# A change to a kernel

A Trainium2 kernel in raw Bass. Each change is traced through the code before it is run; then its result is given, and at the end why.

## The inputs

From the reference program:

~~~python
kernel_name = 'mk_decoder_preln_d1_seqx_r4_8a4c88'
~~~

The reference program's inputs, by name, type and shape:

~~~text
x: float32 [4, 1024, 256]
ctx_1024: float32 [4, 154, 256]
L0_attn_W_in: float32 [256, 1024]
L0_attn_conv_w: float32 [512, 4]
L0_attn_conv_b: float32 [512]
L0_attn_W_x: float32 [512, 32]
L0_attn_W_dt: float32 [512, 512]
L0_attn_b_dt: float32 [512]
L0_attn_A_log: float32 [512, 16]
L0_attn_D: float32 [512]
L0_attn_W_out: float32 [512, 256]
L0_xattn_hW: float32 [256, 256]
L0_xattn_hb: float32 [256]
L0_xattn_cW: float32 [256, 256]
L0_xattn_cb: float32 [256]
L0_xattn_qW: float32 [256, 256]
L0_xattn_qb: float32 [256]
L0_xattn_kW: float32 [256, 256]
L0_xattn_kb: float32 [256]
L0_xattn_vW: float32 [256, 256]
L0_xattn_vb: float32 [256]
L0_xattn_oW: float32 [256, 256]
L0_xattn_ob: float32 [256]
L0_ffn_norm_weight: float32 [256]
L0_ffn_gate_weight: bfloat16 [8, 256]
L0_ffn_gate_bias: bfloat16 [8]
L0_ffn_mlp1_weight: bfloat16 [8, 512, 256]
L0_ffn_mlp1_bias: bfloat16 [8, 512]
L0_ffn_mlp2_weight: bfloat16 [8, 256, 256]
L0_ffn_mlp2_bias: bfloat16 [8, 256]
~~~

## The kernel

This version passes the check below. Parts that the changes do not touch are left out, as marked.

~~~python
from contextlib import ExitStack
import concourse.bass as bass
from concourse import mybir
F32 = mybir.dt.float32
BF16 = mybir.dt.bfloat16
U32 = mybir.dt.uint32
ACT = mybir.ActivationFunctionType
ALU = mybir.AluOpType
AX_X = mybir.AxisListType.X
P = 128
HALF = 512
EPS = 1e-5
# ... lines 13 to 15 left out
def decoder_layer(nc, t, out):
    B, S, D = t["x"].shape
    DI = t["W_dt"].shape[0]
    N = t["A_log"].shape[1]
    KTAPS = t["conv_w"].shape[1]
    PAD = KTAPS - 1
    E = t["gate_wT"].shape[1]
    I = t["mlp2_wT"].shape[1]
    LK = t["ctxT"].shape[1] // B
    DK, CT, TT = D // P, DI // P, S // P
    NH = S // HALF
    TH = TT // NH
    KEYS = LK // 2
    ALLK = B * LK
# ... lines 30 to 32 left out
    kqd = nc.dram_tensor("kq_rows", (B * P, DK * LK), F32, kind="Internal").ap()
    vod = nc.dram_tensor("vo_rows", (B * KEYS, 2 * D), F32, kind="Internal").ap()
    k_rowd = nc.dram_tensor("key_bias_rows", (B, LK), F32, kind="Internal").ap()
# ... lines 36 to 39 left out
    with ExitStack() as ctx:
# ... lines 41 to 58 left out
        kq = sb("kq", [P, DK, LK])
        vo = sb("vo", [KEYS, 2, D])
        w_qo = sb("w_qo", [P, DK, D])
        rows = sb("rows", [64, S])
# ... lines 63 to 70 left out
        nfT = sb("nfT", [P, DK, S], BF16)
# ... lines 72 to 74 left out
        b_bc = sb("b_bc", [P, NH, HALF])
# ... lines 76 to 79 left out
        xc16 = sb("xc16", [P, TT, D], BF16)
        work = sb("work", [P, 10240])
        wbc = sb("wbc", [P, 2, HALF])
        res = sb("res", [P, TH, D])
        mix = sb("mix", [P, TH * D], BF16)
# ... lines 85 to 104 left out
        TANH_AT = 8192
        NORM_AT = TANH_AT - 8 * TT
# ... lines 107 to 116 left out
        def small(*shape):
# ... lines 118 to 122 left out
            return work[:, o[0] - n:o[0]].rearrange(
                f"p ({' '.join(names)}) -> p {' '.join(names)}", **dict(zip(names[:-1], shape)))
        lg16 = small(TT, E // 2).bitcast(BF16)
        lg, m8, i8f, comb = (small(TT, E) for _ in range(4))
        i8 = small(TT, 8).bitcast(U32)
# ... lines 128 to 155 stand in the diff
        GATE_BANK, LINEAR_BANK = 4, 5
        EVICTED = 2
        SUMMED = TT - EVICTED
        def decay_in(d, alone):
            bank = HT_BANKS + (d % 2) * 2 if alone else HT_BANKS
            return ps[:, bank:bank + 2, :].rearrange("p a t -> p (a t)")
        w_first = sem("w_first")
        w_early = sem("w_early")
        w_fold = sem("w_fold")
        w_late = sem("w_late")
        passed = sem("passed")
        consts = sem("consts")
# ... lines 168 to 171 left out
        fold_kept = sem("fold_kept")
        fold_stored = sem("fold_stored")
        kv_loaded = sem("kv_loaded")
# ... lines 175 to 194 left out
        dve_freed = sem("dve_freed")
# ... lines 196 to 200 left out
        soft_ready = sem("soft_ready")
# ... lines 202 to 243 left out
        steps = [("S", d, c) for c in halves for d in range(CT)]
# ... lines 245 to 267 left out
        class Phase:
# ... lines 269 to 279 left out
            def wait_mm(self, eng, job):
                eng.wait_ge(mm_ready, self.before[0] + self.jobs.index(job) + 1)
            def wait_taken(self, eng, job):
                by_dve = job in self.taken[1]
                eng.wait_ge(dve_freed if by_dve else act_freed,
                            self.before[1 + by_dve] + self.taken[by_dve].index(job) + 1)
            def wait_bank(self, eng, job):
                i = self.jobs.index(job)
                same = [n for n in range(i) if self.banks[n] == self.banks[i]]
                if same:
                    self.wait_taken(eng, self.jobs[same[-1]])
# ... lines 291 to 296 left out
        def phase_between(b):
            if isinstance(b, int) and b == 0:
                return Phase(None, 0, False, True, [0, 0, 0])
            before = [n + (b - 1) * m for n, m in zip(total_a, total_both)]
            if isinstance(b, int):
                return Phase(b - 1, None, True, False, before)
            return Phase(b - 1, b, True, True, before)
# ... lines 304 to 319 stand in the diff
            return b * N + hf * (N // 2) + it * 2 + par
        ITS = N // 4
# ... lines 322 to 324 left out
        def turns(eng, body):
            for hf in range(2):
                for par in range(2):
                    body(hf, 0, par, par == 0)
# ... lines 329 to 334 stand in the diff
            phases(phase_between(0))
            loop(0, None)
            with eng.Fori(1, B) as b:
                phases(phase_between(b))
                loop(b, b - 1)
            phases(phase_between(B))
            loop(None, B - 1)
        @block.sync
        def _(sp):
# ... lines 344 to 354 left out
            for dst, name in ((w_x, "W_x"), (w_dt, "W_dt"), (w_out, "W_out")):
                sp.dma_start(dst[:, :, :], t[name].rearrange("(k p) n -> p k n", p=P)).then_inc(w_early, 16)
            sp.dma_start(a_log.rearrange("p (k n) -> p k n", n=N),
                         t["A_log"].rearrange("(k p) n -> p k n", p=P)).then_inc(w_early, 16)
            sp.dma_start(w2_raw.rearrange("p (e k f) -> p e k f", e=E, k=2),
                         t["mlp2_wT"].rearrange("e (k p) f -> p e k f", p=P)).then_inc(w_late, 16)
            sp.dma_start(w1[:, :].rearrange("p (e k f) -> p e k f", e=E, k=DK),
                         t["mlp1_wT"].rearrange("e (k p) f -> p e k f", p=P)).then_inc(w_late, 16)
            sp.dma_start(bias1_raw[:, :], t["mlp1_bT"]).then_inc(w_late, 16)
            sp.dma_start(bias2_raw[32:32 + E, :], t["mlp2_b"]).then_inc(w_late, 16)
            sp.dma_start(gate_w[:, :, :], t["gate_wT"].rearrange("(k p) e -> p k e", p=P)).then_inc(w_late, 16)
            sp.dma_start(gate_b[:, :, :], t["gate_b"].partition_broadcast(P)).then_inc(w_late, 16)
# ... lines 367 to 379 stand in the diff
                    wait_apart(sp, dbu_ready, (r + 1) * (N * CT) + DBU_CREDIT)
# ... lines 381 to 386 stand in the diff
                    ph.wait_mm(sp, ("Y", CT - 1, NH - 1))
                    sp.sem_inc(passed, 1)
                    load_x(b, xn_a, x_in)
                if r is not None:
                    ph.wait_taken(sp, ("V", TT - 1, 0))
# ... lines 392 to 402 stand in the diff
                    wait_apart(sp, x2_stored, r * 16 + 16)
                    ph.wait_taken(sp, ("CT", 0, NH - 1))
                    sp.dma_start(combd[bass.ds(r * E, E), :], rows[32:32 + E, :]).then_inc(comb_stored, 16)
# ... lines 406 to 408 left out
            def loop(b, bp):
# ... lines 410 to 414 left out
                def store_out(hf):
                    wait_apart(sp, out_ready, bp * 2 + hf + 1)
                    sp.dma_start(out_rows[bass.ds(bp * S + hf * HALF, HALF), :].rearrange("(a p) d -> p a d", p=P),
                                 res[:, :, :]).then_inc(out_stored, 16)
                if bp is not None:
                    load_res(0)
                def loads(hf, first, last):
                    with sp.Fori(first, last) as it:
                        for par in range(2):
                            if b is not None:
                                wait_apart(sp, dbu_ready, state(b, hf, it, par) * CT + CT)
# ... lines 426 to 428 left out
                            if bp is not None:
                                wait_apart(sp, aw_ready, state(bp, hf, it, par) - 1 + EX_CREDIT)
# ... lines 431 to 434 left out
                loads(0, 0, ITS)
# ... lines 436 to 438 left out
                loads(1, 2, ITS - 1)
                if bp is not None:
                    load_res(1)
# ... lines 442 to 447 stand in the diff
        @block.gpsimd
        def _(pool):
# ... lines 450 to 452 left out
            for i, value in enumerate((-LIMIT, ALPHA / 2 * LIMIT, 2 * LIMIT)):
                pool.memset(shift[:, i:i + 1], value).then_inc(shift_set, 1)
            pool.memset(ident[:, :], 0.0).then_inc(consts, 1)
            pool.memset(ones, 1.0).then_inc(consts, 1)
            pool.memset(minus_half[:, :], -0.5).then_inc(consts, 1)
            pool.iota(iota[:, 0, :], [[1, E]], base=0, channel_multiplier=0,
                      allow_small_or_imprecise_dtypes=True).then_inc(consts, 1)
            pool.wait_ge(consts, 1)
            pool.affine_select(out=ident[:, :], in_=ident[:, :], compare_op=ALU.not_equal, fill=1.0, base=0,
                               pattern=[[-1, P]], channel_multiplier=1).then_inc(consts, 1)
            pool.wait_ge(consts, 5)
            pool.tensor_copy(ident16[:, :], ident[:, :]).then_inc(consts, 1)
            def norm_scale(n, row, c):
                tiles = slice(c * TH, (c + 1) * TH)
                pool.wait_ge(ve_ready[n], row * NH + c + 1)
                pool.tensor_tensor(rstd[:, tiles], ve[:, tiles], minus_half[:, tiles], ALU.pow
                                   ).then_inc(rstd_ready[n], 1)
            def phases(ph):
                r, b = ph.c_row, ph.a_row
                if r is not None:
                    for c in halves:
                        for d in range(CT // 2):
                            ph.wait_taken(pool, ("Y", d, c))
                            cols = slice(c * HALF, (c + 1) * HALF)
# ... lines 477 to 493 left out
                if b is not None:
                    for job in steps[0:BATCH]:
                        _, d, c = job
                        ph.wait_taken(pool, job)
                        cols = slice(c * HALF, (c + 1) * HALF)
                        pool.tensor_tensor(dtu[:, d, cols], dt[:, d, cols], xc[:, d, cols],
                                           ALU.mult).then_inc(dtu_ready[0], 1)
            def loop(b, bp):
# ... lines 502 to 512 left out
                def body(hf, it, par, first):
                    w = state(b, hf, it, par)
                    pool.wait_ge(b_loaded[par], (b * 2 * ITS + hf * ITS + it) * 16 + 16)
                    if hf == 0 and first:
                        pool.wait_ge(dtu_ready[0], b * BATCH + BATCH)
                    for d in range(CT):
                        if d >= 1 and hf == 0 and first:
                            pool.wait_ge(dtu_ready[1], b * (CT * NH - BATCH) + d)
                        pool.wait_ge(hT_ready, (w - 1) * TT + HT_READY_CREDIT)
                        pool.tensor_tensor(slot(par, d), dtu[:, d, :], b_bcs[par], ALU.mult
                                           ).then_inc(dbu_ready, 1)
                    if not (hf == 0 and first):
                        add_evicted(hf, it, par)
                        if bp is not None:
                            weigh(hf, it, par)
# ... lines 528 to 531 left out
                if bp is not None:
                    weigh(1, ITS, 0)
                add_evicted(1, ITS, 0)
            over_rows(pool, phases, loop)
        @block.scalar
        def _(act):
            act.sem_inc(g_ready, 1)
            act.sem_inc(l_ready, 1)
            for dst, name in ((qwT, "qWT"), (cwT, "cWT"), (kwT, "kWT"), (vwT, "vWT"), (owT, "oWT")):
                act.dma_start(dst, t[name].rearrange("(k p) f -> p k f", p=P)).then_inc(w_fold, 16)
# ... lines 542 to 548 stand in the diff
            act.dma_start(ob_row, t["ob"].rearrange("(a f) -> a f", a=1)).then_inc(w_fold, 16)
            def scale_weights():
                act.wait_ge(w_early, 4 * 16)
                act.activation(a_neg[:, :], a_log, ACT.Exp).then_inc(act_scaled, 1)
                act.wait_ge(act_scaled, 1)
                act.activation(a_neg[:, :], a_neg[:, :], ACT.Copy, scale=-1.0).then_inc(act_scaled, 1)
                act.activation(w_out[:, :, :], w_out[:, :, :], ACT.Copy, scale=0.5).then_inc(act_scaled, 1)
            def keep_folded(first, last_one):
# ... lines 557 to 575 stand in the diff
                        last = act.activation(w_qo[:, k, :], bank[:, 0:D], ACT.Copy)
# ... lines 577 to 583 stand in the diff
                def conv_in(d):
                    for c in halves:
                        ph.wait_mm(act, ("X", d, c))
                        act.activation(xp[:, d % 2, PAD + c * HALF:PAD + (c + 1) * HALF],
                                       ph.bank(("X", d, c)), ACT.Copy).then_inc(act_freed, 1)
# ... lines 589 to 591 left out
                def soft_exps(batch):
                    for i in batch:
                        act.wait_ge(cap_ready, b * CT * NH + i + 1)
                        act.activation(soft[:, i, :], soft[:, i, :], ACT.Exp).then_inc(soft_exp, 1)
                def soft_logs(batch):
                    for i in batch:
                        act.wait_ge(soft_exp, b * CT * NH + i + 1)
# ... lines 599 to 604 left out
                def score_exps(c):
                    act.wait_ge(negm_ready, r * NH + c + 1)
# ... lines 607 to 632 left out
                if r is not None:
# ... lines 634 to 636 left out
                    for c in halves:
                        for job in tiles_of("PT", c):
                            ph.wait_mm(act, job)
                            act.activation(probsT[0:KEYS, job[1], c * HALF:(c + 1) * HALF],
# ... lines 641 to 653 stand in the diff
                                       ).then_inc(act_freed, 1)
                if r is not None:
                    for a in range(TT):
                        act.wait_ge(x16_ready, r * TT + a + 1)
                        act.activation(square[:, a, :], xc16[:, a, :], ACT.Square, accum_out=ssq[:, a:a + 1]
# ... lines 659 to 661 left out
                if r is not None:
                    for _, k, c in both("N"):
                        ph.wait_mm(act, ("N", k, c))
# ... lines 665 to 674 left out
                if r is not None:
                    for c in halves:
                        ph.wait_mm(act, ("CT", 0, c))
                        act.activation(rows[32:32 + E, c * HALF:(c + 1) * HALF], ph.bank(("CT", 0, c))[0:E, :],
                                       ACT.Copy).then_inc(act_freed, 1)
# ... lines 680 to 692 left out
            def loop(b, bp):
# ... lines 694 to 701 left out
                def evict(hf, it, par):
# ... lines 703 to 705 left out
                    for e in range(EVICTED):
                        wait_apart(act, hT_ready, w * TT + (e + 1 + HT_READY_CREDIT))
                        act.activation(evicted[:, e, :], ps[:, e % HT_BANKS, :], ACT.Copy,
                                       scale=c_tok[:, e, bass.ds(n, 1)]).then_inc(evict_ready, 1)
                def gate_chain(hf, it, par, j):
                    s = state(bp, hf, it, par)
                    bank = ps[:, GATE_BANK, :]
                    def relu():
                        wait_apart(act, p1_ready, s * 4 + (j * 2 + 1))
                        act.activation(bank, bank, ACT.Relu, scale=-1.0,
                                       bias=bias1[:, bass.ds(it * 8 + (par * 4 + j), 1)]).then_inc(both_gate, 1)
                    def tanh_neg():
# ... lines 718 to 721 left out
                        act.activation(bank, bank, ACT.Identity, bias=shift[:, 0:1]).then_inc(both_neg, 1)
                    return relu, tanh_neg
                def linear_in(hf, it, par, j):
                    bank = ps[:, LINEAR_BANK, :]
                    wait_apart(act, p1_ready, state(bp, hf, it, par) * 4 + (j * 2 + 2))
                    act.activation(bank, bank, ACT.Relu, scale=-1.0,
                                   bias=bias1[:, bass.ds(it * 8 + (par * 4 + 2 + j), 1)]).then_inc(both_linear, 1)
                def clip(n):
                    bank = ps[:, LINEAR_BANK, :]
                    wait_apart(act, both_linear, n)
# ... lines 732 to 737 stand in the diff
                    decay(hf, it, par, 0)
                    if running:
                        evict(hf, it, par)
                        if bp is not None:
                            clip(s * 2)
                    decay(hf, it, par, 1)
                    if bp is not None:
# ... lines 745 to 756 stand in the diff
                    ex_g, ex_t, ex_l, _ = ex_sets[par]
                    s = state(bp, hf, it, par)
                    n = state(0, hf, it, par)
                    col = it * 8 + par * 4
                    for j in range(2):
# ... lines 762 to 764 left out
                        act.activation(ex_g[:, j, :], ps[:, GATE_BANK, :], ACT.Relu, scale=-1.0,
                                       bias=bias1[:, bass.ds(col + j, 1)]).then_inc(g_ready, 1)
# ... lines 767 to 769 left out
                        act.activation(ex_l[:, j, :], ps[:, LINEAR_BANK, :], ACT.Relu, scale=-1.0,
                                       bias=bias1[:, bass.ds(col + (2 + j), 1)]).then_inc(l_ready, 1)
# ... lines 772 to 774 left out
                if b is None:
                    with act.Fori(0, 2) as hf:
                        for it in range(ITS):
# ... lines 778 to 784 stand in the diff
            over_rows(act, phases, loop)
        @block.vector
        def _(dve):
# ... lines 788 to 820 left out
            def phases(ph):
# ... lines 822 to 842 left out
                def step(i):
                    _, d, c = steps[i]
# ... lines 845 to 873 left out
                if r is not None:
                    for c in halves:
                        cols = slice(c * HALF, (c + 1) * HALF)
# ... lines 877 to 915 left out
                if r is not None:
                    for c in halves if b is not None else (1,):
                        score_max(c)
                    for c in halves:
                        tiles = slice(c * TH, (c + 1) * TH)
                        ph.wait_taken(dve, ("Q", c * TH + TH - 1, 0))
# ... lines 922 to 930 left out
                if r is not None:
# ... lines 932 to 934 left out
                    norm_apply(ph, 2, xt, xc16, x16_ready, 0)
                    norm_stats(ph, 2, xt, 1)
                    norm_apply(ph, 2, xt, xc16, x16_ready, 1)
                    mean_square(0)
                if b is not None:
                    if r is None:
                        dve.wait_ge(w_late, 7 * 16)
                        dve.tensor_scalar(w2[:, :], w2_raw, -0.5, None, ALU.mult).then_inc(dve_scaled, 1)
                        dve.tensor_copy(bias2[32:32 + E, :], bias2_raw[32:32 + E, :]).then_inc(dve_scaled, 1)
# ... lines 944 to 950 stand in the diff
                                    ).then_inc(dve_freed, 1)
                if r is not None:
# ... lines 953 to 960 left out
                if b is not None:
                    for i in range(3, BATCH):
                        cap(i)
                    for i in range(CT * NH):
# ... lines 965 to 967 left out
                        if i >= BATCH:
                            _, d, c = steps[i]
                            cols = slice(c * HALF, (c + 1) * HALF)
                            ph.wait_taken(dve, steps[i])
# ... lines 972 to 974 left out
            def route(ph):
                r = ph.c_row
                ph.wait_mm(dve, ("G", 0, 0))
                dve.tensor_tensor(lg16[:, :, :], ph.bank(("G", 0, 0))[:, 0:TT * E].rearrange("p (a e) -> p a e", e=E),
                                  gate_b[:, :, :].broadcast_to([P, TT, E]), ALU.add).then_inc(dve_freed, 1)
# ... lines 980 to 1003 left out
            def loop(b, bp):
# ... lines 1005 to 1047 left out
                def body(hf, it, par, first):
                    second = hf == 1 and isinstance(it, int) and par == 1
                    running = not (hf == 0 and first)
                    if bp is not None:
                        s = state(bp, hf, it, par)
                    scan(hf, it, par, 0)
                    if running:
                        accumulate(hf, it, par, 2)
                        accumulate(hf, it, par, 3)
                        if bp is not None:
                            linear_product(s - 1, 1 - par, 1)
                    if bp is not None and second:
                        finalize(0, 0)
                        finalize(0, 1)
                    scan(hf, it, par, 1)
                    if running:
                        accumulate(hf, it, par, 4)
                        accumulate(hf, it, par, 5)
                    if bp is not None:
                        gate_product(hf, it, par, 0)
                        if second:
                            finalize(0, 2)
                    scan(hf, it, par, 2)
                    if running:
                        accumulate(hf, it, par, 6)
                    if bp is not None:
                        linear_product(s, par, 0)
                        if second:
                            finalize(0, 3)
                    scan(hf, it, par, 3)
                    if running:
                        accumulate(hf, it, par, 7)
                    if bp is not None:
                        gate_product(hf, it, par, 1)
                        if second:
                            finalize(0, 4)
                def expert_only(hf, it, par, first):
# ... lines 1085 to 1102 left out
                    dve.wait_ge(wbc_loaded[par], (bp * 2 * ITS + hf * ITS + it) * 16 + 16)
# ... lines 1104 to 1111 left out
                else:
                    turns(dve, body)
                    if bp is not None:
                        linear_product(state(bp, 1, ITS, 0) - 1, 1, 1)
                    for a in range(EVICTED, TT):
                        accumulate(1, ITS, 0, a)
                if bp is not None:
                    for part in range(5):
                        finalize(1, part)
            over_rows(dve, phases, loop)
            assert links == {"a": LINKS_A * 2, "c": LINKS_C * 2}
        @block.tensor
# ... lines 1124 to 1153 stand in the diff
                        mm = pe.matmul(dst, left, right, start=(n == 0), stop=(n == len(pairs) - 1))
                    mm.then_inc(fold_ready, 1)
            def product(bank, pairs):
                for n, (left, right) in enumerate(pairs):
                    mm = pe.matmul(bank, left, right, start=(n == 0), stop=(n == len(pairs) - 1))
                return mm
            def transposes(ph, job, src, idn):
                _, k, c = job
# ... lines 1162 to 1166 left out
            def phases(ph):
                r, b = ph.c_row, ph.a_row
                if r is None:
                    pe.wait_ge(consts, 6)
# ... lines 1171 to 1174 left out
                if b is not None:
                    ph.wait_taken(pe, ("B", 0, NH - 1) if r is None else ("CT", 0, NH - 1))
                    ph.wait_taken(pe, steps[5])
            def job_z(ph, r, b, job):
                _, d, c = job
                ph.wait_bank(pe, job)
                if c == 0 and d < HT_BANKS:
                    pe.wait_ge(hT_used, r * (N * SUMMED) + (N * SUMMED - HT_BANKS + d + 1 + HT_CREDIT))
# ... lines 1183 to 1203 left out
            def job_x(ph, r, b, job):
                _, d, c = job
# ... lines 1206 to 1211 left out
            def job_t2(ph, r, b, job):
                pe.wait_ge(xn_c_ready, r * TT + (job[2] + 1) * TH)
                transposes(ph, job, xn_c, ident)
            def job_q(ph, r, b, job):
                a = job[1]
                pe.wait_ge(kv_loaded, r * 48 + 48)
                ph.wait_bank(pe, job)
                ph.wait_taken(pe, ("T2", DK - 1, a // TH))
                dst = ph.bank(job)[:, 0:LK]
                for k in range(DK):
                    pe.matmul(dst, xcT[:, k, a * P:(a + 1) * P], kq[:, k, :], start=(k == 0), stop=False)
                pe.matmul(dst, ones[0:1, :], rows[0:1, 0:LK], start=False, stop=True).then_inc(mm_ready, 1)
            def job_pt(ph, r, b, job):
                _, k, c = job
                pe.wait_ge(probs_ready, r * TT + (c + 1) * TH)
# ... lines 1227 to 1231 left out
            def job_v(ph, r, b, job):
                a = job[1]
                ph.wait_bank(pe, job)
                ph.wait_taken(pe, ("PT", 1, a // TH))
                tok = slice(a * P, (a + 1) * P)
                dst = ph.bank(job)[:, 0:D]
                for k in range(DK):
                    pe.matmul(dst, xcT[:, k, tok], w_qo[:, k, :], start=(k == 0), stop=False)
                for k in range(2):
                    mm = pe.matmul(dst, probsT[0:KEYS, k, tok], vo[:, k, :], start=False, stop=(k == 1))
# ... lines 1242 to 1250 stand in the diff
                pe.wait_ge(xc_ready, b * CT + CT)
                product(ph.bank(job)[0:2 * N, :], [(w_x[:, d, :], xc[:, d, c * HALF:(c + 1) * HALF])
                                                   for d in range(CT)]).then_inc(mm_ready, 1)
            def job_c(ph, r, b, job):
                ph.wait_bank(pe, job)
                ph.wait_taken(pe, ("B", 0, NH - 1))
# ... lines 1257 to 1261 left out
            def job_s(ph, r, b, job):
                _, d, c = job
# ... lines 1264 to 1266 left out
            def job_n(ph, r, b, job):
                _, k, c = job
                pe.wait_ge(nf_ready, r * TT + (c + 1) * TH)
# ... lines 1270 to 1275 left out
            def job_g(ph, r, b, job):
                pe.wait_ge(w_late, 7 * 16)
                ph.wait_bank(pe, job)
                ph.wait_taken(pe, ("N", DK - 1, NH - 1))
# ... lines 1280 to 1304 left out
            def loop(b, bp):
# ... lines 1306 to 1318 left out
                def bias_product(hf):
                    pe.wait_ge(mix_taken, bp * 2 + hf + 1)
                    if b is None and hf == 0:
                        phase_between(B).wait_taken(pe, ("CT", 0, NH - 1))
# ... lines 1323 to 1338 left out
                def down(hf, it, par, tiles):
# ... lines 1340 to 1342 left out
                    elif hf == 1:
                        down_products(s - lag, (par - lag) % 2, (E + par - lag) * 2 * D, tiles)
                def up(hf, it, par, j, g):
                    taken = both_a if g else both_u
                    pe.wait_ge(taken, state(bp, hf, it, par) * 2 + (j + HALF_CREDIT))
                    up_product(hf, it, par, j, g)
                def body(hf, it, par, first):
# ... lines 1350 to 1355 stand in the diff
                        if hf == 0 and first:
# ... lines 1357 to 1365 stand in the diff
                            bias_product(hf)
                        down(hf, it, par, (0,))
                        up(hf, it, par, 1, 1)
                        down(hf, it, par, (1,))
                def expert_only(hf, it, par, first):
                    if not (hf == 0 and first):
# ... lines 1372 to 1374 left out
                    if hf == 0 and first:
                        bias_product(hf)
                    down(hf, it, par, (1,))
                    if hf == 1 and isinstance(it, int) and par == 1:
                        bias_product(hf)
# ... lines 1380 to 1386 stand in the diff
                        down_products(state(bp, 1, ITS - 1, 1) + 1 - back, (2 - back) % 2, (E - back) * 2 * D)
            over_rows(pe, phases, loop)
def kernel(**inputs):
# ... lines 1390 to 1394 left out
    E, I2, D = v[ffn + "mlp1_weight"].shape
# ... lines 1396 to 1418 left out
~~~

## The check

Each version is built for the chip and then run in the instruction-level simulator with its race detector on. The run must end, and the outputs must be finite and agree with the reference within bounds. A version can fail by a data race, a semaphore race, a deadlock, NaN or inf, wrong values, a read of memory that it has not written, or a refusal by the build. The simulator fills memory that was never written with NaN and refuses most reads of bytes that still belong to an earlier tile.

## Change 1, to the kernel above

~~~diff
--- before.py
+++ after.py
@@ -128,28 +128,36 @@
         tw = small(4, TT)
         tden = small(1, TT)[:, 0, :]
         eq = small(2, TT, E)
-        o = [0]
+        spare = nfT[:, :, :].rearrange("p k s -> p (k s)").bitcast(F32).rearrange("p (a d) -> p a d", d=D)
+        spare16 = xc16[:, :, :].rearrange("p a d -> p (a d)").bitcast(F32).rearrange("p (a d) -> p a d", d=D)
+        qwT, cwT = (res[:, i * 2:i * 2 + 2, :] for i in range(2))
+        kwT, vwT = (spare[:, i * 2:i * 2 + 2, :] for i in range(2))
+        owT, wqh = (spare16[:, i * 2:i * 2 + 2, :] for i in range(2))
+        FOLD_AT = 6144
+        hwb = work[:, FOLD_AT:FOLD_AT + DK * (D + 1)].rearrange("p (k f) -> p k f", k=DK)
+        o = [FOLD_AT + DK * (D + 1)]
         def part(n):
             o[0] += n
             return work[:, o[0] - n:o[0]]
-        qwT, cwT = (res[:, i * 2:i * 2 + 2, :] for i in range(2))
-        kwT, vwT = (b_bc[:, i, :].rearrange("p (k f) -> p k f", k=DK) for i in range(2))
-        owT = part(DK * D).rearrange("p (k f) -> p k f", k=DK)
-        hwb = part(DK * (D + 1)).rearrange("p (k f) -> p k f", k=DK)
-        wqh = part(DK * D).rearrange("p (k f) -> p k f", k=DK)
-        ctxT, cT, kT = (part(DK * ALLK).rearrange("p (k f) -> p k f", k=DK) for _ in range(3))
-        vT = ctxT
         fbias = part(4 * DK).rearrange("p (n k) -> p n k", n=4)
         bq = part(DK).rearrange("p (k n) -> p k n", n=1)
-        o_row = part(D)
-        ob_row = part(D)[0:1, :]
         a_log = part(CT * N)
+        assert o[0] <= 6912
+        cT = work[:, 6912:6912 + DK * ALLK].rearrange("p (k f) -> p k f", k=DK)
+        kT = [work[:, 6912 + DK * ALLK:6912 + (DK + 1) * ALLK], wbc[:, :, :].rearrange("p a t -> p (a t)")[:, 0:ALLK]]
+        assert 6912 + (DK + 1) * ALLK <= 9216
+        vT = kT
+        flat_res = res[:, :, :].rearrange("p a d -> p (a d)")
+        flat_kq = kq[:, :, :].rearrange("p k f -> p (k f)")
+        ctxT = [[mix[:, 0:2 * (ALLK // 2)].bitcast(F32), flat_kq],
+                [wbc[:, :, :].rearrange("p a t -> p (a t)")[:, 640:640 + ALLK // 2],
+                 w_qo[:, :, :].rearrange("p k d -> p (k d)")[:, 0:ALLK // 2]]]
+        kq_all = [flat_res[:, i * DK * LK:(i + 1) * DK * LK] for i in range(B - 1)] + [flat_kq]
+        vo_all = [nfT[:, :, :].rearrange("p k s -> p (k s)").bitcast(F32)[0:KEYS, :], work[0:KEYS, 6912:6912 + TH * D]]
+        k_row = rows[0:1, 0:ALLK]
+        o_row, ob_row = (vo[0:1, i, :] for i in range(2))
         bias1_raw = wbc[:, 0, 0:E * 2].bitcast(BF16)
         bias2_raw = wbc[:, 1, 0:D // 2].bitcast(BF16)
-        kq_all = part(DK * ALLK).rearrange("p (b k f) -> p b k f", b=B, k=DK)
-        k_row = part(ALLK)[0:1, :]
-        vo_all = dt[:, :, :].rearrange("p a s -> p (a s)")[0:KEYS, E * D:E * D + 2 * B * D]
-        assert o[0] <= NORM_AT
         w2_raw = dt[:, :, :].rearrange("p a d -> p (a d)")[:, 0:E * D].bitcast(BF16)
         ps = ctx.enter_context(nc.psum_tensor("ps", [P, 8, HALF], F32))
         HT_BANKS = 2
@@ -304,16 +312,18 @@
         def wait_apart(eng, sem, value):
             eng.wait_ge(sem, value)
             eng.sem_inc(passed, 1)
-        FOLD_LOADS = 6 + 1 + 1 + 4
+        FOLD_LOADS = 6 + 4 + 1 + 4
         fold_jobs = ([("WQH", k, 0) for k in range(DK)] + [("c", k, c) for k in range(DK) for c in range(2)] +
                      [("k", k, c) for k in range(DK) for c in range(2)] +
-                     [("v", k, c) for k in range(DK) for c in range(2)] +
                      [("KQ", k, c) for k in range(DK) for c in range(2)] +
-                     [("KROW", 0, c) for c in range(2)] + [("WQO", k, 0) for k in range(DK)] +
+                     [("KROW", 0, c) for c in range(2)] +
+                     [("v", k, c) for k in range(DK) for c in range(2)] + [("WQO", k, 0) for k in range(DK)] +
                      [("OROW", 0, 0)] + [("VO", i, 0) for i in range(2 * B)])
         KCH = ALLK // 2
         assert KCH <= HALF
-        FOLD_BANK = 4 + CT * NH
+        FOLD_BANKS = (6, 7)
+        FOLD_STEP = 2
+        assert FOLD_STEP * N >= len(fold_jobs)
         def fold_at(job):
             return fold_jobs.index(job) + 1
         def state(b, hf, it, par):
@@ -329,6 +339,11 @@
                 with eng.Fori(1, ITS) as it:
                     for par in range(2):
                         body(hf, it, par, False)
+        def turns_apart(body):
+            for hf in range(2):
+                for it in range(ITS):
+                    for par in range(2):
+                        body(hf, it, par, it == 0 and par == 0)
         STORE_CREDIT = 16
         block = ctx.enter_context(nc.Block())
         def over_rows(eng, phases, loop):
@@ -367,13 +382,6 @@
             sp.dma_start(norm_w[:, :], t["norm_w"].partition_broadcast(P)).then_inc(w_late, 16)
             sp.wait_ge(act_scaled, 3)
             sp.dma_start(w_outd, w_out[:, :, :].rearrange("p k n -> p (k n)")).then_inc(w_out_saved, 16)
-            sp.wait_ge(fold_kept, len(fold_jobs))
-            sp.dma_start(kqd.rearrange("(b p) (k f) -> p b k f", p=P, k=DK), kq_all).then_inc(fold_stored, 16)
-            sp.dma_start(vod.rearrange("(b p) f -> p b f", p=KEYS),
-                         vo_all.rearrange("p (b f) -> p b f", b=B)).then_inc(fold_stored, 16)
-            sp.dma_start(k_rowd.rearrange("b (o f) -> o b f", o=1), k_row.rearrange("o (b f) -> o b f", b=B)
-                         ).then_inc(fold_stored, 16)
-            sp.wait_ge(fold_stored, 3 * 16)
             def phases(ph):
                 r, b = ph.c_row, ph.a_row
                 if r is not None:
@@ -381,6 +389,11 @@
                     wait_apart(sp, hT_ready, (r + 1) * (N * TT) + HT_READY_CREDIT)
                     sp.dma_start(w_out[:, :, :].rearrange("p k n -> p (k n)"), w_outd).then_inc(w_out_loaded, 16)
                     load_x(r, xt, [xt_loaded, xt_loaded])
+                    sp.dma_start(kq[:, :, :], kqd[bass.ds(r * P, P), :].rearrange("p (k f) -> p k f", k=DK)
+                                 ).then_inc(kv_loaded, 16)
+                    sp.dma_start(vo[:, :, :], vod[bass.ds(r * KEYS, KEYS), :].rearrange("p (k f) -> p k f", k=2)
+                                 ).then_inc(kv_loaded, 16)
+                    sp.dma_start(rows[0:1, 0:LK], k_rowd[bass.ds(r, 1), :]).then_inc(kv_loaded, 16)
                 else:
                     sp.wait_ge(w_out_saved, 16)
                 if r is not None and b is not None:
@@ -392,11 +405,6 @@
                     sp.dma_start(x2d[bass.ds(r * S, S), :].rearrange("(a p) d -> p a d", p=P),
                                  xt[:, :, :]).then_inc(x2_stored, 16)
                 if b is not None:
-                    sp.dma_start(kq[:, :, :], kqd[bass.ds(b * P, P), :].rearrange("p (k f) -> p k f", k=DK)
-                                 ).then_inc(kv_loaded, 16)
-                    sp.dma_start(vo[:, :, :], vod[bass.ds(b * KEYS, KEYS), :].rearrange("p (k f) -> p k f", k=2)
-                                 ).then_inc(kv_loaded, 16)
-                    sp.dma_start(rows[0:1, 0:LK], k_rowd[bass.ds(b, 1), :]).then_inc(kv_loaded, 16)
                     ph.wait_taken(sp, ("B", 0, NH - 1))
                     sp.dma_start(bd[bass.ds(b * N, N), :], bc_sb[0:N, :]).then_inc(b_stored, 16)
                 if r is not None:
@@ -442,6 +450,18 @@
                 loads(1, ITS - 1, ITS)
                 if bp is not None:
                     store_out(1)
+                else:
+                    sp.wait_ge(fold_kept, len(fold_jobs))
+                    sp.dma_start(kqd[0:(B - 1) * P, :].rearrange("(b p) f -> p b f", p=P),
+                                 flat_res[:, 0:(B - 1) * DK * LK].rearrange("p (b f) -> p b f", b=B - 1)
+                                 ).then_inc(fold_stored, 16)
+                    sp.dma_start(kqd[(B - 1) * P:B * P, :], kq_all[B - 1]).then_inc(fold_stored, 16)
+                    for i in range(2):
+                        sp.dma_start(vod[i * 2 * KEYS:(i + 1) * 2 * KEYS, :].rearrange("(b p) f -> p b f", p=KEYS),
+                                     vo_all[i].rearrange("p (b f) -> p b f", b=2)).then_inc(fold_stored, 16)
+                    sp.dma_start(k_rowd.rearrange("b (o f) -> o b f", o=1),
+                                 k_row.rearrange("o (b f) -> o b f", b=B)).then_inc(fold_stored, 16)
+                    sp.wait_ge(fold_stored, 5 * 16)
             sp.sem_inc(out_stored, STORE_CREDIT)
             over_rows(sp, phases, loop)
             sp.wait_ge(out_stored, B * 2 * 16 + STORE_CREDIT)
@@ -542,7 +562,9 @@
             act.dma_start(hwb[:, :, 0:D], t["hW"].rearrange("(k p) f -> p k f", p=P)).then_inc(w_fold, 16)
             act.dma_start(hwb[:, :, D:D + 1], t["hb"].rearrange("(k p o) -> p k o", p=P, o=1),
                           allow_slow_non_contiguous=True).then_inc(w_fold, 16)
-            act.dma_start(ctxT, t["ctxT"].rearrange("(k p) f -> p k f", p=P)).then_inc(w_fold, 16)
+            for k in range(DK):
+                for c in range(2):
+                    act.dma_start(ctxT[k][c], t["ctxT"][k * P:(k + 1) * P, c * KCH:(c + 1) * KCH]).then_inc(w_fold, 16)
             for i, name in enumerate(("qb", "cb", "kb", "vb")):
                 act.dma_start(fbias[:, i, :], t[name].rearrange("(k p) -> p k", p=P),
                               allow_slow_non_contiguous=True).then_inc(w_fold, 16)
@@ -557,19 +579,20 @@
                 act.wait_ge(w_fold, (FOLD_LOADS + 1) * 16)
                 for i in range(first, min(last_one, len(fold_jobs))):
                     what, k, c = fold_jobs[i]
-                    bank = ps[:, (FOLD_BANK + i) % 8, :]
+                    bank = ps[:, FOLD_BANKS[i % 2], :]
                     keys = slice(c * KCH, (c + 1) * KCH)
                     act.wait_ge(fold_ready, i + 1)
                     if what == "WQH":
                         act.activation(wqh[:, k, :], bank[:, 0:D], ACT.Copy)
                         last = act.activation(bq[:, k, :], bank[:, D:D + 1], ACT.Identity, bias=fbias[:, 0, k:k + 1])
                     elif what in "ckv":
-                        dst = {"c": cT, "k": kT, "v": vT}[what]
-                        last = act.activation(dst[:, k, keys], bank[:, 0:KCH], ACT.Identity,
+                        dst = cT[:, k, keys] if what == "c" else kT[k][:, keys]
+                        last = act.activation(dst, bank[:, 0:KCH], ACT.Identity,
                                               bias=fbias[:, 1 + "ckv".index(what), k:k + 1])
                     elif what == "KQ":
-                        last = act.activation(kq_all[:, c * (B // 2):(c + 1) * (B // 2), k, :],
-                                              bank[:, 0:KCH].rearrange("p (b f) -> p b f", b=B // 2), ACT.Copy)
+                        for i in range(B // 2):
+                            last = act.activation(kq_all[c * (B // 2) + i][:, k * LK:(k + 1) * LK],
+                                                  bank[:, i * LK:(i + 1) * LK], ACT.Copy)
                     elif what == "KROW":
                         last = act.activation(k_row[:, keys], bank[0:1, 0:KCH], ACT.Copy)
                     elif what == "WQO":
@@ -577,7 +600,7 @@
                     elif what == "OROW":
                         last = act.activation(o_row[0:1, :], bank[0:1, 0:D], ACT.Copy)
                     else:
-                        last = act.activation(vo_all[:, k * D:(k + 1) * D], bank[0:KEYS, 0:D], ACT.Copy)
+                        last = act.activation(vo_all[k // 4][:, k % 4 * D:(k % 4 + 1) * D], bank[0:KEYS, 0:D], ACT.Copy)
                     last.then_inc(fold_kept, 1)
             def phases(ph):
                 r, b = ph.c_row, ph.a_row
@@ -641,13 +664,9 @@
                                            ph.bank(job)[0:KEYS, :], ACT.Copy).then_inc(act_freed, 1)
                 if b is not None:
                     for d in (2, 3):
-                        if r is None:
-                            keep_folded((d - 2) * 8, (d - 1) * 8)
                         silu_tanh(d)
                     if r is None:
-                        keep_folded(16, len(fold_jobs))
                         scale_weights()
-                        act.wait_ge(fold_stored, 3 * 16)
                     for c in halves:
                         ph.wait_mm(act, ("B", 0, c))
                         act.activation(bc_sb[:, c * HALF:(c + 1) * HALF], ph.bank(("B", 0, c))[0:2 * N, :], ACT.Copy
@@ -732,6 +751,7 @@
                     act.activation(bank, bank, ACT.Relu, scale=-1.0, bias=shift[:, 2:3]).then_inc(both_clipped, 1)
                 def body(hf, it, par, first):
                     running = not (hf == 0 and first)
+                    n = state(0, hf, it, par)
                     if bp is not None:
                         s = state(bp, hf, it, par)
                         chains = [gate_chain(hf, it, par, j) for j in range(2)]
@@ -745,12 +765,16 @@
                         for part in chains[0]:
                             part()
                     decay(hf, it, par, 2)
-                    if bp is not None:
+                    if bp is None:
+                        keep_folded(n * FOLD_STEP, n * FOLD_STEP + 1)
+                    else:
                         linear_in(hf, it, par, 0)
                         clip(s * 2 + 1)
                         chains[1][0]()
                     decay(hf, it, par, 3)
-                    if bp is not None:
+                    if bp is None:
+                        keep_folded(n * FOLD_STEP + 1, n * FOLD_STEP + 2)
+                    else:
                         chains[1][1]()
                         linear_in(hf, it, par, 1)
                 def expert_only(hf, it, par):
@@ -778,7 +802,10 @@
                             for par in range(2):
                                 expert_only(hf, it, par)
                     return
-                turns(act, body)
+                if bp is None:
+                    turns_apart(body)
+                else:
+                    turns(act, body)
                 evict(1, ITS, 0)
                 if bp is not None:
                     clip(state(bp, 1, ITS, 0) * 2)
@@ -944,7 +971,6 @@
                         dve.tensor_scalar(bias1[:, :], bias1_raw[:, :], -1.0, LIMIT, ALU.mult, ALU.add
                                           ).then_inc(dve_scaled, 1)
                         dve.wait_ge(dve_scaled, 5)
-                        dve.wait_ge(fold_stored, 3 * 16)
                     ph.wait_mm(dve, ("C", 0, 0))
                     dve.tensor_copy(c_tok[:, :, :],
                                     ph.bank(("C", 0, 0)).rearrange("p (a n) -> p a n", n=2 * N)[:, 0:TT, N:2 * N]
@@ -1124,30 +1150,29 @@
         def _(pe):
             pe.sem_inc(p2_ready, EX_CREDIT)
             pe.sem_inc(hT_ready, HT_READY_CREDIT)
-            def fold(ph):
-                pe.wait_ge(w_fold, (FOLD_LOADS + 1) * 16)
-                pe.wait_ge(consts, 6)
-                for i, (what, k, c) in enumerate(fold_jobs):
-                    bank = ps[:, (FOLD_BANK + i) % 8, :]
+            def fold(first, last_one):
+                if first == 0:
+                    pe.wait_ge(w_fold, (FOLD_LOADS + 1) * 16)
+                for i in range(first, min(last_one, len(fold_jobs))):
+                    what, k, c = fold_jobs[i]
+                    bank = ps[:, FOLD_BANKS[i % 2], :]
                     cols = slice(k * P, (k + 1) * P)
                     keys = slice(c * KCH, (c + 1) * KCH)
-                    need = {"WQH": 0, "c": 0, "k": fold_at(("c", 1, 1)), "v": fold_at(("k", 1, 1)),
+                    need = {"WQH": 0, "c": 0, "k": fold_at(("c", 1, 1)), "v": fold_at(("KROW", 0, 1)),
                             "KQ": fold_at(("k", 1, 1)), "KROW": fold_at(("k", 1, 1)), "WQO": fold_at(("WQH", 1, 0)),
                             "OROW": fold_at(("WQH", 1, 0)), "VO": fold_at(("OROW", 0, 0))}[what]
-                    need = max(need, i - 7)
-                    if i < 8:
-                        ph.wait_taken(pe, ph.jobs[FOLD_BANK + i - 8])
+                    need = max(need, i - 1)
                     if need:
                         pe.wait_ge(fold_kept, need)
                     pairs = {"WQH": lambda: [(qwT[:, q, cols], hwb[:, q, :]) for q in range(DK)],
-                             "c": lambda: [(cwT[:, q, cols], ctxT[:, q, keys]) for q in range(DK)],
+                             "c": lambda: [(cwT[:, q, cols], ctxT[q][c]) for q in range(DK)],
                              "k": lambda: [(kwT[:, q, cols], cT[:, q, keys]) for q in range(DK)],
                              "v": lambda: [(vwT[:, q, cols], cT[:, q, keys]) for q in range(DK)],
-                             "KQ": lambda: [(wqh[:, q, cols], kT[:, q, keys]) for q in range(DK)],
-                             "KROW": lambda: [(bq[:, q, :], kT[:, q, keys]) for q in range(DK)],
+                             "KQ": lambda: [(wqh[:, q, cols], kT[q][:, keys]) for q in range(DK)],
+                             "KROW": lambda: [(bq[:, q, :], kT[q][:, keys]) for q in range(DK)],
                              "WQO": lambda: [(wqh[:, q, cols], owT[:, q, :]) for q in range(DK)],
                              "OROW": lambda: [(bq[:, q, :], owT[:, q, :]) for q in range(DK)] + [(ones[0:1, 0:1], ob_row)],
-                             "VO": lambda: [(vT[:, q, k * KEYS:(k + 1) * KEYS], owT[:, q, :]) for q in range(DK)]
+                             "VO": lambda: [(vT[q][:, k * KEYS:(k + 1) * KEYS], owT[:, q, :]) for q in range(DK)]
                                    + [(ones[0:1, 0:KEYS], o_row[0:1, :])]}[what]()
                     for n, (left, right) in enumerate(pairs):
                         dst = bank[0:left.shape[1], 0:right.shape[1]]
@@ -1242,9 +1267,6 @@
                 mm.then_inc(mm_ready, 1)
             def job_b(ph, r, b, job):
                 c = job[2]
-                if r is None and c == 0:
-                    fold(ph)
-                    pe.wait_ge(fold_kept, len(fold_jobs))
                 if r is None:
                     pe.wait_ge(w_early, 4 * 16)
                 ph.wait_bank(pe, job)
@@ -1350,6 +1372,7 @@
                     def transposes_of(tiles):
                         if not (hf == 0 and first):
                             transpose_states(state(b, hf, it, par) - 1, 1 - par, tiles)
+                    n = state(0, hf, it, par)
                     transposes_of((0, 1))
                     if bp is not None:
                         up(hf, it, par, 0, 0)
@@ -1357,9 +1380,13 @@
                             phase_between(b).wait_taken(pe, steps[-1])
                             bias_product(hf)
                     transposes_of((2, 3, 4, 5))
-                    if bp is not None:
+                    if bp is None:
+                        fold(n * FOLD_STEP, n * FOLD_STEP + 1)
+                    else:
                         up(hf, it, par, 0, 1)
                     transposes_of((6, 7))
+                    if bp is None:
+                        fold(n * FOLD_STEP + 1, n * FOLD_STEP + 2)
                     if bp is not None:
                         up(hf, it, par, 1, 0)
                         if hf == 1 and isinstance(it, int) and par == 1:
@@ -1380,7 +1407,10 @@
                 if b is None:
                     turns(pe, expert_only)
                 else:
-                    turns(pe, body)
+                    if bp is None:
+                        turns_apart(body)
+                    else:
+                        turns(pe, body)
                     transpose_states(state(b, 1, ITS - 1, 1), 1, range(TT))
                 if bp is not None:
                     for back in range(lag, 0, -1):
~~~

### Trace

1. Hunks in order.
- Operands: fold operands leave their own `work`/`b_bc`/`dt` areas for `res`, `nfT`, `xc16`, `mix`, `kq`, `w_qo`, `wbc`, `vo`, `rows` and `work[6144:]`.
- Constants: `FOLD_LOADS` becomes 6+4+1+4, "v" jobs move after "KROW", and the eight rotating banks become `FOLD_BANKS = (6, 7)` with `FOLD_STEP = 2`.
- `turns_apart`: an unrolled form of `turns`.
- sync: fold stores move to the end of `loop(0, None)` (five DMAs), and `kq`/`vo`/`rows` loads move to the `r` phases.
- scalar: four `ctxT` loads, eviction through two banks, `keep_folded` moved into `body`, and the `fold_stored` wait dropped.
- vector: the `fold_stored` wait is dropped.
- tensor: `fold` moves from `job_b` into the loop body, and `ph.wait_taken(pe, ph.jobs[FOLD_BANK + i - 8])` goes.

2. Shapes. The old `kwT` put DK·D into 512 columns, so DK=2 and D=256. `b_bc` and the halves give NH=2, S=1024, TT=8, TH=4. `vo_all` has two pieces of two rows, so B=4. The `res` slices need 3·2·LK ≤ 1024; LK=154 (ALLK=616, KCH=308, KEYS=77) fits every offset: `cT` is 6912..8144, `kT[0]` 8144..8760, `kT[1]` is wbc 0..616, `ctxT[1][0]` is wbc 640..948. The job count is 2+4+4+4+2+4+2+1+8 = 31, within 2·N=32 if N=16. `hwb` ends at 6658, `fbias` at 6666, `bq` at 6668, and `a_log` (64 columns for CT=4) at 6732, under 6912.

3. Do the aliases destroy a live operand?
- KQ results go over `qwT`/`cwT` in `res` and over `ctxT[0][1]` in `kq`. KQ needs `fold_at(("k", 1, 1))` = 10, so WQH and c have been evicted.
- v writes `kT`, and needs `fold_at(("KROW", 0, 1))` = 16, so KQ and KROW have read it.
- VO writes over `vwT` in `nfT` and `cT` in `work`, and needs OROW = 23, after all v jobs at 17..20.
- WQO writes `w_qo` over `ctxT[1][1]`, long after c.
- `o_row` and `ob_row` are different `vo` rows.

These close by the `need` table. The inner `for i in range(B // 2)` shadows `i`, but `bank` is already taken and the outer loop reassigns `i`.

4. Load count: five weights, hW, hb, four ctxT, four biases and ob are 16, and the wait is `(FOLD_LOADS + 1) * 16` = 16·16. It closes. `consts` left `fold`, but `pe.wait_ge(consts, 6)` stays in `phases` for `r is None`.

5. Does `kT[1]` overwrite `bias1_raw`/`bias2_raw` before VectorE reads them? The first k eviction is job 6, at state 3. By then TensorE has transposed earlier states, which depend on VectorE scans issued after `dve.wait_ge(dve_scaled, 5)`. Closed. VectorE's dropped wait guarded `vo_all` in `dt`, which is no longer there.

6. Deadlock? At state n, TensorE issues job 2n after transposes 2..5 and job 2n+1 after 6, 7. ScalarE evicts 2n after `decay(…, 2)` and 2n+1 after `decay(…, 3)`. `evict` for the running states lies earlier in that body. The tightest case is n=11: job 23 (VO) needs 23 kept, and job 22 is kept by ScalarE after its second-last decay, which awaits nothing from job 23. n=15 gives job 30 and an empty range for 31. No cycle shows in the printed lines.

7. Stores and reloads. sync waits `fold_kept` 31, stores five pieces, waits 5·16 = 80, and only then enters `phases(phase_between(1))`, where row `r=0` is reloaded with three `kv_loaded` increments. `job_q` waits `r * 48 + 48`. Counts and DRAM order close.

8. Banks 6 and 7 inside `loop(0, None)`. GATE and LINEAR are 4 and 5, state transposes use the `HT_BANKS = 2` low banks, and `decay_in(d, True)` uses 2–3 or 4–5. So nothing in the printed loop body itself competes for 6 and 7. But who held them just before?

9. The old code cycled banks: `(FOLD_BANK + i) % 8` with the guard on `ph.jobs[FOLD_BANK + i - 8]`, FOLD_BANK=12. That matches jobs placed by index modulo 8, with 12 jobs (four transposes, eight X) ahead. The `banks` table itself is left out. Continuing the cycle, B is 4, 5, C is 6, and the eight S jobs take 7, 0, 1, 2, 3, 4, 5, 6, so `steps[7]` is in bank 6. If S is instead laid out from bank 0, `steps[6]` and `steps[7]` are in 6 and 7. Under either placement a late step owns a fold bank.

10. What does TensorE wait for before job 0? At the end of `phases`: `ph.wait_taken(pe, ("B", 0, NH - 1))` and `ph.wait_taken(pe, steps[5])`. At state 0, `transposes_of` does nothing, since `hf == 0 and first`. Then `fold(0, 1)` waits `w_fold` 256, loaded early, and `need = max(0, -1)` = 0, so no `fold_kept` wait. Job 1 likewise has need 0. Nothing printed waits for `steps[6]` or `steps[7]`.

11. Could another order cover it? Matmul order on TensorE says nothing about when another engine has evicted the bank. A step's "taken" comes late: gpsimd and VectorE wait for it before using `dt`. The sibling branch has the missing wait: for `bp` not None, `phase_between(b).wait_taken(pe, steps[-1])` stands directly before `bias_product(hf)`. So the `steps[5]` wait does not cover the last step, and banks other than the low ones need the extra wait. The `bp is None` branch gets none. Lines 1306–1318 are left out, but a wait there would make that one redundant.

12. Consequence. TensorE writes `bank[0:128, 0:257]` of bank 6 (then 7) while the reader of the last step's [128, 512] result has only finished `steps[5]`. The Trainium skill's PSUM page says a TensorE write and another engine's access in the same bank and quadrant at once raise a collision, even at different columns. Here the columns overlap too, so a write-after-read hazard exists even without exact simultaneity.

13. Ranking: aliasing, counts and progress close on printed lines. The unguarded first write of fold banks 6/7 against the last S eviction remains, and it is met at state 0 of row 0, before anything downstream. Wrong `dt` values would follow, but the race detector would meet it first. The only doubt is the hidden bank table. Forecast: a data race on PSUM.

Verdict before the run: it fails with a data race (chance of passing: 21 in 100).

### Result

The version failed with a data race.

~~~text
PsumBankConflict: PSUM bank conflict (core 0): PE WRITE(ps) and the earlier DVE READ(ps) both use PSUM bank 7, partitions 0-31, and nothing orders them: the earlier instruction is DVE instruction #68 and engine PE is only synchronized with DVE instructions through #66.
Prior Instruction I-3667 : DVE TensorScalarPtr wait:S[soft_ready]>=7 out=[dt.float32@dt_set+2560:[[4096, 128], [1, 512]]] in=[dt.float32@ps_set+3584:[[4096, 128], [1, 512]], dt.float32@chan_set+6:[[12, 128], [1, 1]], dt.float32@work_set+3072:[[10240, 128], [1, 512]]] op0=AluOpType.add reverse0=False op1=AluOpType.max reverse1=False apply_transpose=False is_tensor_scalar_addr=False is_scalar_tensor_tensor=True is_tensor_tensor_scan=False negate_second_output=False  update:S[dve_freed]++1
Current Instruction I-6373 :  PE Matmult out=[dt.float32@ps_set+3584:[[4096, 128], [1, 257]]] in=[dt.float32@work_set+6144:[[10240, 128], [1, 257]], dt.float32@res_set+128:[[1024, 128], [1, 128]]] start_tensor_calc=True stop_tensor_calc=False tile_size=(128, 128) tile_position=(0, 0) 
~~~

## Trying a fix

Step 10 found it: job 1, the WQH fold of `k` = 1, writes bank 7 (`ps_set+3584`) while DVE #68, behind `soft_ready` >= 7, evicts `steps[6]` to `dt_set+2560`. PE knows DVE only through #66. A wait for `steps[-1]` before both first fold jobs is needed.

~~~diff
--- before.py
+++ after.py
@@ -1154,4 +1154,5 @@
                 if first == 0:
                     pe.wait_ge(w_fold, (FOLD_LOADS + 1) * 16)
+                    phase_between(0).wait_taken(pe, steps[-1])
                 for i in range(first, min(last_one, len(fold_jobs))):
                     what, k, c = fold_jobs[i]
~~~

VectorE evicts the steps in order, so its count for `steps[-1]` also covers #68 and both fold banks. Later jobs reuse the banks behind `need`, which is at least `i - 1`. A new deadlock is unlikely: the last eviction belongs to the phase before the loop and appears to need nothing from a fold job. The remaining risk is a second fault in the many new aliases, whose loop uses are partly left out. Chance of passing: 77 in 100.

The patched version passed the check.

The run confirms that one wait before the fold orders bank 7; the patched version was not run on a chip. It cures the fault. "before both first fold jobs is needed" goes further than the message: it reports job 1, and a wait for `steps[6]` directly before that job would order the reported pair. The bank of `steps[7]` is not printed; if it is neither 6 nor 7, waiting for `steps[-1]` before job 0 gives up some permitted overlap. That VectorE evicts in order rests partly on left-out lines.

## Why change 1 failed

Two engines on one PSUM bank and quadrant must be ordered; the message and the Trainium skill's PSUM page both rest on this. Before the change, `fold` ran in `job_b`, and `ph.wait_taken(pe, ph.jobs[FOLD_BANK + i - 8])` guarded its first eight banks.

On a chip, overlap would raise `PSUM_COLLISION` and corrupt the read, and an early write would replace data feeding `dt`; how often is not run.

The trace in hindsight. Steps 10 and 11 decided it. Step 9 rested on the left-out bank table, and both its layouts are false: "the eight S jobs take 7, 0, 1, 2, 3, 4, 5, 6" puts `steps[6]` in bank 5, and "`steps[6]` and `steps[7]` are in 6 and 7" puts it in bank 6; the message shows bank 7. Step 12's "the last step's [128, 512] result" and step 13's "against the last S eviction" go further than the message: the reported read is `steps[6]`, the second last. Step 13's "first write of fold banks 6/7" goes further than the message, which reports only job 1 in bank 7. Step 11's "banks other than the low ones need the extra wait" is too wide as well: the sibling branch runs `up(hf, it, par, 0, 0)` before that wait. The message settles step 13's doubt about hidden banks for bank 7, and the patched version's run raises no fault from the aliases, counts or job order.

To carry over. When work that borrows PSUM banks moves to another phase, find the accesses by other engines to each bank and quadrant around the new place and check that they are ordered against its own, directly or through other waits, especially where a guard on the first uses was deleted with the move.
